# A change to a kernel

A Trainium2 kernel in raw Bass. Each change is traced through the code before it is run; then its result is given, and at the end why.

## The kernel

This version passes the check below. Parts that the changes do not touch are left out, as marked.

~~~python
from contextlib import ExitStack
import numpy as np
import concourse.bass as bass
from concourse import mybir
F32 = mybir.dt.float32
BF16 = mybir.dt.bfloat16
I32 = mybir.dt.int32
ALU = mybir.AluOpType
ACT = mybir.ActivationFunctionType
AX = mybir.AxisListType.X
P = 128
B, SQ, D = 8, 256, 256
HEADS, HD = 16, 16
IMG, CTX = 257, 1601
TXT = CTX - IMG
NT_ALL = -(-CTX // P)
NT_SHORT = 4
SHORT_LEN = NT_SHORT * P - IMG
MIXED = IMG // P
S_ALL = NT_ALL + 1
QT = SQ // P
TOK = B * SQ
NTOK = TOK // P
SPLIT = 6 * HD
EXTRA = P - SPLIT
# ... lines 26 to 28 left out
EXPERTS, SLOTS, RANK, TOPK = 8, 8, 8, 6
INTER, SHARED = 176, 352
I2 = INTER - P
E_ALL = EXPERTS * SLOTS
CH = 512
NCH = TOK // CH
CT = CH // P
EPS_LN, EPS_RMS = 1e-5, 1e-6
MAGIC = 0x5F3759DF
W1C = 4 * P
# ... lines 39 to 46 stand in the diff
    "sg_done", "h_done", "d_full", "dw_done", "y_full", "y_done",
)
class Chain:
    def __init__(self, eng, sem):
        self.eng, self.sem, self.n = eng, sem, 0
    def did(self, ins):
        ins.then_inc(self.sem, 1)
        self.n += 1
        return self.n
    def need(self, n):
        self.eng.wait_ge(self.sem, n)
    def link(self, ins):
        self.need(self.did(ins))
def clear(nc, sems):
    with nc.Block() as block:
        @block.gpsimd
        def _(pool):
            for s in sems:
                pool.sem_clear(s)
def rsqrt(dve, c, y, v, t):
# ... lines 67 to 73 stand in the diff
def spread(ap, at, n):
    ap = ap.unsqueeze(at)
    shape = list(ap.shape)
    shape[at] = n
    return ap.broadcast_to(shape)
def attention(nc, g, NT, tag):
    S = NT + 1
    chunks = [list(range(c, min(c + 4, NT))) for c in range(0, NT, 4)]
    NC = len(chunks)
    kind = [0 if k < MIXED else 1 if k == MIXED else 2 for k in range(NT)]
    W = NT * P
    bank, x1 = g["bank"], g["x1"]
    with ExitStack() as ctx:
        def sb(n, s, d=F32):
            return ctx.enter_context(nc.sbuf_tensor(f"{n}_{tag}", s, d))
        sems = []
        def sem(n):
            sems.append(g["sems"][n])
            return sems[-1]
        PREFETCH = int(NT == NT_SHORT)
        double = lambda n, s, d=F32: [sb(f"{n}_{j}", s, d) for j in range(1 + PREFETCH)]
        KT = double("KT", [P, HEADS, W], BF16)
        QX = double("QX", [P, HEADS, SQ], BF16)
        Vx = double("Vx", [P, S, HEADS, 2 * HD])
        Kst = sb("Kst", [P, 4 * HEADS, SPLIT], BF16)
        Qst = sb("Qst", [P, QT * HEADS, SPLIT], BF16)
        M6 = sb("M6", [P, QT * HEADS, EXTRA], BF16)
        KV = sb("KV", [P, NT, 2 * D])
        xn = sb("xn", [P, QT, D])
# ... lines 103 to 111 stand in the diff
        mx = sb("mx", [P, QT * HEADS, 2])
        mxt = sb("mxt", [P, QT * HEADS, NC])
        PT = sb("PT", [P, 1 + PREFETCH, GRP, 4, SQ])
        PB = PT.shape[1]
        ctxT = (double("ctxT", [P, S, 2, P]) if PREFETCH else
                [PT[:].rearrange("p a i k n -> p (a i k n)")[:, 0:S * 2 * P].rearrange("p (s k n) -> p s k n", s=S, k=2)])
        Osb = sb("Osb", [P, 2 * SQ])
        rden = sb("rden", [P, 4, GRP])
        att = sb("att", [P, QT, D]) if NT == NT_SHORT else xn
        at1 = sb("at1", [P, QT, GRP, HD])
        at2 = sb("at2", [P, QT, GRP, HD])
        attT = sb("attT", [P, 2, SQ]) if NT == NT_SHORT else xnT
# ... lines 124 to 129 stand in the diff
            flag = sctx.enter_context(nc.sbuf_tensor(f"flag_{tag}", [P, 1], F32))
            with nc.Block() as block:
                @block.sync
                def _(sp):
                    sp.dma_start(krow[SPLIT:P, :], g["key_rows"][:, 0:W]).then_inc(loaded, 16)
                    if PREFETCH:
                        sp.dma_start(ctxT[0][:], g["ctxT"][0, :, 0:S * 2 * P].rearrange("p (s k n) -> p s k n", s=S, k=2)
                                     ).then_inc(ctx_once, 16)
                        sp.wait_ge(ctx_once, 16)
# ... lines 139 to 160 stand in the diff
                                                    g["vmask"][:, s:s + 1], None, ALU.add))
                    c.did(dve.scalar_tensor_tensor(kz[:], g["is_txt"][:, 0:NT], flag[:, 0:1],
                                                   g["is_img"][:, 0:NT], ALU.mult, ALU.add))
# ... lines 164 to 178 stand in the diff
        m5_full, m5_free = sem("bank5_full"), sem("bank5_free")
# ... lines 180 to 193 stand in the diff
            if j >= 2:
                eng.wait_ge(free[j % 2], j // 2)
            return bank(6 + j % 2)
        def see(eng, u):
            j = at[u]
            eng.wait_ge(full[j % 2], j // 2 + 1)
            return bank(6 + j % 2)
        def copied(eng, u):
            j = at[u]
            eng.wait_ge(free[j % 2], j // 2 + 1)
        def load_keys(sp, b, par):
            sp.dma_start(ctxT[par][:, :, :, :], g["ctxT"][bass.ds(b, 1), :, 0:S * 2 * P]
                         .rearrange("o p (s k n) -> p (o s) k n", s=S, k=2)).then_inc(ctx_in, 16)
        def parts_of(ci):
            n = QT if ci < 0 else len(chunks[ci])
            st = Qst if ci < 0 else Kst
            src = (q[:] if ci < 0 else KV[:, chunks[ci][0]:chunks[ci][0] + n, 0:D]).rearrange("p t (h d) -> p t h d", d=HD)
            rows = st[:, 0:n * HEADS, :].rearrange("p a (j d) -> p a j d", d=HD)
            return n, src, lambda j: rows[:, :, j, :].rearrange("p (t h) d -> p t h d", h=HEADS)
        def step(front=None, back=None, ahead=None):
            if front:
                fb, fp = front
            if back:
                bb, bp = back
            with nc.Block() as block:
                @block.sync
                def _(sp):
# ... lines 221 to 227 left out
                    if loads:
                        sp.wait_ge(ctx_in, 16 * loads)
                @block.gpsimd
                def _(pool):
                    if not front:
                        return
                    cp = lambda o, i: pool.tensor_scalar(o, i, 1.0, 0.0, ALU.mult, ALU.add)
                    for k in range(NT):
                        copied(pool, ("kv", k))
                        v = KV[:, k, D:2 * D].rearrange("p (h d) -> p h d", d=HD)
                        for s in ([k] if k < MIXED else [k, k + 1] if k == MIXED else [k + 1]):
                            pool.tensor_scalar(Vx[fp][:, s, :, 0:HD], v, g["vmask"][:, s:s + 1], 0.0, ALU.mult, ALU.add)
# ... lines 240 to 248 stand in the diff
                def _(act):
                    def square(i, src):
# ... lines 251 to 272 stand in the diff
                        act.activation(KT[fp][0:SPLIT, 2 * hp:2 * hp + 2, ci * 4 * P:ci * 4 * P + w],
                                       see(act, u).bitcast(BF16)[0:SPLIT, 0:2 * w].rearrange("p (h n) -> p h n", h=2),
                                       ACT.Copy).then_inc(free[at[u] % 2], 1)
                    def exponentials(n):
                        unit, i = n // GRP, n % GRP
                        ci = unit % NC
                        if i == 0 and unit >= PB:
                            act.wait_ge(p_used, unit - PB + 1)
                        act.wait_ge(st_full, n + 1)
                        w = len(chunks[ci]) * SQ
                        act.activation(PT[:, unit % PB, i, 0:len(chunks[ci]), :].rearrange("p k n -> p (k n)"),
                                       g["pair"](n % 2)[:, 0:w], ACT.Exp).then_inc(st_free, 1)
                    def copy_sums(gr):
                        act.wait_ge(p_used, (gr + 1) * NC)
                        if gr:
                            act.wait_ge(m5_full, gr)
                        act.activation(Osb[:], bank(4), ACT.Copy).then_inc(o_copied, 1)
                    def exponential_units(lo, hi):
                        for n in range(lo * NC, hi * NC):
                            exponentials(n)
                            if n % (GRP * NC) == 1 and n > GRP * NC:
                                copy_sums(n // (GRP * NC) - 1)
# ... lines 295 to 310 stand in the diff
                        exponential_units(10, 12)
                    if front:
                        first_parts(0)
                    if back:
                        exponential_units(12, 16)
                        copy_sums(3)
                    if front:
                        for ci in range(NC):
                            if ci:
                                first_parts(ci)
                            for hp in range(HEADS // 2):
                                key_rows(ci, hp)
                        o = see(act, ("mt",)).bitcast(BF16)
                        for i in range(2):
                            act.activation(QX[fp][SPLIT:P, i:HEADS:GRP, :],
                                           o[EXTRA * i:EXTRA * (i + 1), :].rearrange("p (a n) -> p a n", a=GRP), ACT.Copy)
                @block.vector
# ... lines 328 to 354 stand in the diff
                        rsqrt(dve, c, rs[:], ms[:], tmp[:])
                        c.did(dve.tensor_scalar(rs[:, 0:QT], rs[:, 0:QT], float(HD) ** -0.5, None, ALU.mult))
                        c.link(dve.tensor_tensor(rs[:, QT:QT + NT], rs[:, QT:QT + NT], kz[:], ALU.mult))
                        for i in range(QT):
                            ins = dve.scalar_tensor_tensor(q[:, i, :], q[:, i, :], rs[:, i:i + 1], g["gq"][:],
                                                           ALU.mult, ALU.mult)
                        ins.then_inc(qn_done, 1)
                        for k in range(NT):
                            ins = dve.scalar_tensor_tensor(KV[:, k, 0:D], KV[:, k, 0:D], rs[:, QT + k:QT + k + 1],
                                                           g["gk"][:, kind[k], :], ALU.mult, ALU.mult)
                        ins.then_inc(kn_done, 1)
# ... lines 366 to 376 stand in the diff
                        u = ("qt", hq)
                        dve.tensor_copy(QX[fp][0:SPLIT, 4 * hq:4 * hq + 4, :],
# ... lines 379 to 399 stand in the diff
                            dst = M6[:, :, 1 + j:5 + j:3]
                            ins = dve.tensor_copy(dst, mx[:])
                            c.link(ins) if j < 2 else ins.then_inc(m_done, 1)
                            if j < 2:
                                c.link(dve.tensor_tensor(mx[:], mx[:], dst, ALU.subtract))
                        o = see(dve, ("mt",)).bitcast(BF16)
                        for i in range(2, GRP):
                            ins = dve.tensor_copy(QX[fp][SPLIT:P, i:HEADS:GRP, :],
                                                  o[EXTRA * i:EXTRA * (i + 1), :].rearrange("p (a n) -> p a n", a=GRP))
                        ins.then_inc(free[at[("mt",)] % 2], 1)
# ... lines 410 to 423 left out
                        c.did(dve.tensor_tensor(xs, xs, spread(g["bo"][:], 1, QT), ALU.add))
# ... lines 425 to 427 left out
                    def output():
                        xs = x1[:, bass.ds(bb * QT, QT), :]
                        dve.wait_ge(m5_full, 6)
                        dve.tensor_tensor(xs, bank(5).rearrange("p (t n) -> p t n", t=QT), xs, ALU.add).then_inc(m5_free, 1)
# ... lines 432 to 469 left out
                def _(pe):
                    def project_keys(k):
                        o = take(pe, ("kv", k))
                        todo = [(s, w, kk) for s, w in ([(k, 0)] if k < MIXED else [(k, 0), (k + 1, 1)] if k == MIXED else
                                                        [(k + 1, 1)]) for kk in range(2)]
                        for n, (s, w, kk) in enumerate(todo):
                            ins = pe.matmul(o, ctxT[fp][:, s, kk, :], g["wkv"][:, w, kk, :],
                                            start=(n == 0), stop=(n == len(todo) - 1))
                        ins.then_inc(full[at[("kv", k)] % 2], 1)
                    def query_columns():
                        pe.wait_ge(xn_done, 1)
                        o = take(pe, ("xn",))
                        for k in range(2):
                            for i in range(QT):
                                ins = pe.transpose(o[:, k * SQ + i * P:k * SQ + (i + 1) * P], xn[:, i, k * P:(k + 1) * P], idf[:])
                        ins.then_inc(full[at[("xn",)] % 2], 1)
                    def project_queries():
                        o = take(pe, ("q",))
                        copied(pe, ("xn",))
                        for i in range(QT):
                            for k in range(2):
                                ins = pe.matmul(o[:, i * D:(i + 1) * D], xnT[:, k, i * P:(i + 1) * P], g["wq"][:, k, :],
# ... lines 492 to 499 stand in the diff
                        o = take(pe, u).bitcast(BF16)
                        for i in range(4):
                            for kk in range(QT):
                                ins = pe.transpose(o[0:SPLIT, (i * QT + kk) * P:(i * QT + kk + 1) * P],
                                                   Qst[:, kk * HEADS + 4 * hq + i, :], idb[:])
                        ins.then_inc(full[at[u] % 2], 1)
                    def key_rows(ci, hp):
                        n = len(chunks[ci])
                        u = ("kt", ci, hp)
                        o = take(pe, u).bitcast(BF16)
                        for i in range(2):
                            for kk in range(n):
                                ins = pe.transpose(o[0:SPLIT, (i * n + kk) * P:(i * n + kk + 1) * P],
                                                   Kst[:, kk * HEADS + 2 * hp + i, :], idb[:])
# ... lines 514 to 526 stand in the diff
                        for a in range(GRP):
                            for qt in range(QT):
                                ins = pe.transpose(o[:, (a * QT + qt) * P:(a * QT + qt + 1) * P],
                                                   M6[:, qt * HEADS + GRP * a:qt * HEADS + GRP * (a + 1), :]
                                                   .rearrange("p h e -> p (h e)"), idb[:])
                        ins.then_inc(full[at[("mt",)] % 2], 1)
                    def scores(n):
                        unit, i = n // GRP, n % GRP
                        h = unit // NC * GRP + i
                        if n >= 2:
                            pe.wait_ge(st_free, n - 1)
                        for kk, k in enumerate(chunks[unit % NC]):
                            ins = pe.matmul(g["pair"](n % 2)[:, kk * SQ:(kk + 1) * SQ],
# ... lines 540 to 562 left out
                    def score_units(lo, hi):
                        for n in range(lo * NC, hi * NC):
                            scores(n)
                            if n % GRP == 1 and n > GRP:
                                values(n // GRP - 1)
                            if n % (GRP * NC) == 3 and n > GRP * NC:
                                sums_to_tokens(n // (GRP * NC) - 1)
                    def output_rows():
                        pe.wait_ge(att_done, HEADS // GRP)
# ... lines 572 to 577 left out
                    def output():
                        pe.wait_ge(m5_free, 5)
                        for i in range(QT):
                            for k in range(2):
                                ins = pe.matmul(bank(5)[:, i * D:(i + 1) * D], attT[:, k, i * P:(i + 1) * P], g["wo"][:, k, :],
                                                start=(k == 0), stop=(k == 1))
                        ins.then_inc(m5_full, 1)
                    if front:
                        if PREFETCH == 0:
                            pe.wait_ge(ctx_in, 16)
# ... lines 588 to 611 stand in the diff
                        three_parts(-1)
                        for hq in range(2):
                            query_rows(hq)
                    if back:
                        score_units(12, 14)
                    if front:
                        for hq in range(2, HEADS // 4):
                            query_rows(hq)
                    if back:
                        score_units(14, 16)
                        values(HEADS // GRP * NC - 1)
                    for ci in range(NC if front else 0):
# ... lines 624 to 644 left out
        if PREFETCH:
            step(front=(0, 0), ahead=(1, 1))
            clear(nc, sems)
            with nc.Fori(0, B // 2 - 1) as pair:
                b = pair * 2
                step(front=(b + 1, 1), back=(b, 0), ahead=(b + 2, 0))
                clear(nc, sems)
                step(front=(b + 2, 0), back=(b + 1, 1), ahead=(b + 3, 1))
                clear(nc, sems)
            step(front=(B - 1, 1), back=(B - 2, 0))
            clear(nc, sems)
            step(back=(B - 1, 1))
            clear(nc, sems)
        else:
            with nc.Fori(0, B) as b:
                step(front=(b, 0))
                clear(nc, sems)
                step(back=(b, 0))
                clear(nc, sems)
def routing(nc, g, ctx0):
    bank, x1, xT = g["bank"], g["x1"], g["xT"]
    with ExitStack() as ctx:
        def sb(n, s, d=F32):
            return ctx.enter_context(nc.sbuf_tensor(n, s, d))
        sems = []
        def sem(n):
            sems.append(g["sems"][n])
            return sems[-1]
        bn = sb("r_bn", [P, CT, 6])
        mv = sb("r_mv", [P, CT, 2])
# ... lines 675 to 677 left out
        xn = sb("r_xn", [P, CT, D])
# ... lines 679 to 696 left out
        w_in, dvc = sem("r_w_in"), sem("r_dvc")
        with nc.Block() as block:
            @block.sync
            def _(sp):
# ... lines 701 to 703 left out
            def _(dve):
# ... lines 705 to 709 left out
        clear(nc, sems)
        pe_s, ac = sem("r_pe"), sem("r_ac")
        xn_d, xT_d, e_in, wd_d = sem("r_xn"), sem("r_xT"), sem("r_exp_in"), sem("r_wd")
        wdT_d, pk_d, wT_d, out_d = sem("r_wdT"), sem("r_packed"), sem("r_wT"), sem("r_out")
        with nc.Fori(0, NCH) as ch:
            with nc.Block() as block:
                @block.vector
                def _(dve):
                    c = Chain(dve, dvc)
                    xin = lambda i: x1[:, bass.ds(ch * CT + i, 1), :].rearrange("p o d -> p (o d)")
# ... lines 720 to 738 left out
                    dve.tensor_tensor(sc_, lg, m1[:].broadcast_to([P, CT, E_ALL]), ALU.subtract).then_inc(e_in, 1)
# ... lines 740 to 749 left out
                    dve.tensor_tensor(left[:], sc[:], left[:], ALU.subtract).then_inc(wd_d, 1)
# ... lines 751 to 757 left out
                    dve.tensor_tensor(fm[:], fm[:], m8[:].broadcast_to([P, CT * EXPERTS, SLOTS]),
                                      ALU.subtract).then_inc(e_in, 1)
# ... lines 760 to 764 left out
                    dve.tensor_tensor(pk[:].rearrange("p t (e k) -> p t e k", k=SLOTS),
                                      fm[:].rearrange("p (t e) k -> p t e k", t=CT),
                                      s8[:].rearrange("p (t e) o -> p t e o", t=CT).broadcast_to([P, CT, EXPERTS, SLOTS]),
                                      ALU.mult).then_inc(pk_d, 1)
# ... lines 769 to 774 left out
                    dve.tensor_tensor(parts[:, 2, :], left_w[:], parts[:, 1, :], ALU.subtract).then_inc(wT_d, 1)
                @block.scalar
                def _(act):
# ... lines 778 to 784 left out
                def _(pe):
# ... lines 786 to 810 left out
                def _(sp):
                    sp.wait_ge(wT_d, 1)
                    sp.dma_start(g["w_dram"][0:E_ALL, bass.ds(ch * CH, CH)], wTs[:]).then_inc(out_d, 16)
# ... lines 814 to 818 left out
            clear(nc, sems)
def experts(nc, g):
    bank, x1, xT = g["bank"], g["x1"], g["xT"]
    with ExitStack() as ctx:
        def sb(n, s, d=F32):
            return ctx.enter_context(nc.sbuf_tensor(n, s, d))
        sems = []
        def sem(n):
            sems.append(g["sems"][n])
            return sems[-1]
# ... lines 829 to 840 left out
        part = sb("part", [P, W1C], BF16)
# ... lines 842 to 849 left out
        w_in = [sem("w_in_a"), sem("w_in_b")]
        sh_in, dvc = sem("sh_in"), sem("e_dvc")
        wm_full, wm_read, wm_done, q_done = sem("wm_full"), sem("wm_read"), sem("wm_done"), sem("qb_done")
        a_full, aw_done, g_full = sem("a_full"), sem("aw_done"), sem("g_full")
        sg_done, h_done = sem("sg_done"), sem("h_done")
        d_full, dw_done, y_full, y_done = sem("d_full"), sem("dw_done"), sem("y_full"), sem("y_done")
        def load(sp, f, j):
# ... lines 857 to 863 left out
            for s in range(2):
                sp.dma_start(WB[j][s * E_ALL:(s + 1) * E_ALL, :],
                             spread(g["w_dram"][bass.ds(f * SLOTS, SLOTS), :], 1, RANK)).then_inc(w_in[j], 16)
# ... lines 867 to 872 left out
        with nc.Block() as block:
            @block.sync
            def _(sp):
# ... lines 876 to 883 left out
            def _(pool):
# ... lines 885 to 888 left out
            def _(pe):
# ... lines 890 to 915 left out
            def _(act):
# ... lines 917 to 923 left out
            def _(dve):
# ... lines 925 to 931 left out
                for ch in range(NCH):
# ... lines 933 to 936 left out
                    dve.tensor_tensor(xs, xs, g["pair"](3), ALU.add).then_inc(y_done, 1)
        clear(nc, sems)
        with nc.Block() as block:
            @block.sync
            def _(sp):
                load(sp, 0, 0)
                sp.wait_ge(w_in[0], LOADS)
        clear(nc, sems)
# ... lines 945 to 948 left out
        with nc.Fori(0, EXPERTS // 2) as pair:
            with nc.Block() as block:
                @block.sync
                def _(sp):
# ... lines 953 to 959 left out
                def _(pool):
                    for j in range(2):
# ... lines 962 to 964 left out
                        pool.tensor_tensor(QB[j][:], QB[j][:], QS[j][:], ALU.mult).then_inc(q_done, 1)
                        pool.wait_ge(q_done, 2 * j + 1)
                        pool.tensor_tensor(DW[j][64:P, 1, :], DW[j][64:P, 1, :], DS[j][64:P, :], ALU.mult).then_inc(q_done, 1)
                @block.tensor
                def _(pe):
# ... lines 970 to 1039 left out
                def _(act):
# ... lines 1041 to 1047 left out
                def _(dve):
# ... lines 1049 to 1066 left out
                    def hidden(n):
                        dve.wait_ge(sg_done, 2 * n + 1)
                        dve.tensor_tensor(hh[n % 2][:, 0, :], out_bank(n, U), sg[:, 0, :], ALU.mult).then_inc(h_done, 1)
                        dve.wait_ge(sg_done, 2 * n + 2)
                        dve.tensor_tensor(hh[n % 2][0:I2, 1, :], out_bank(n, BOTH)[64:64 + I2, :], sg[64:64 + I2, 1, :],
                                          ALU.mult).then_inc(h_done, 1)
                    def weigh_down(n):
                        dve.wait_ge(d_full, n + 1)
                        dve.tensor_tensor(hh[n % 2][64:P, 1, :], bank(A)[64:P, :],
                                          WB[n // NCH][64:P, n % NCH * CH:(n % NCH + 1) * CH], ALU.mult).then_inc(dw_done, 1)
                    def add(n, half):
# ... lines 1078 to 1107 left out
            clear(nc, sems)
def build(nc, a, out):
    g = dict(a)
    with ExitStack() as ctx:
        def sb(n, s, d=F32):
            return ctx.enter_context(nc.sbuf_tensor(n, s, d))
        psum = ctx.enter_context(nc.psum_tensor("psum", [P, 8, 512], F32))
        g["bank"] = lambda n: psum[:, n, :]
        g["pair"] = lambda n: psum[:, 2 * n:2 * n + 2, :].rearrange("p a n -> p (a n)")
        g["w_dram"] = nc.dram_tensor("w_dram", (E_ALL + SLOTS, TOK), F32).ap()
        g["wp_dram"] = nc.dram_tensor("wp_dram", (EXPERTS + 1, 3, SLOTS, TOK), BF16).ap()
        g["sems"] = {n: ctx.enter_context(nc.semaphore(n)) for n in SEMAPHORES}
# ... lines 1120 to 1126 stand in the diff
            bq, gq, bo = ab("bq", [P, D]), ab("gq", [P, D]), ab("bo", [P, D])
            bkv, gk = ab("bkv", [P, 3, 2 * D]), ab("gk", [P, 3, D])
            vmask, is_img, is_txt = ab("vmask", [P, S_ALL]), ab("is_img", [P, NT_ALL]), ab("is_txt", [P, NT_ALL])
            ln, isfew = ab("ln", [P, 1], I32), ab("isfew", [P, 1], I32)
            lf, lg = ab("lf", [P, 1]), ab("lg", [P, 1])
            pairs = [(idf[:], a["ident"]), (row[:], a["row_no"]), (wq[:], a["wqT"]), (wkv[:], a["wkvT"]), (wo[:], a["woT"]),
# ... lines 1133 to 1145 stand in the diff
                    sp.dma_start(bkv[0:1, 1, :], a["bkv"][0:1]).then_inc(stored, 16)
                    sp.dma_start(gk[0:1, 1, :], a["gk"][0:1]).then_inc(stored, 16)
# ... lines 1148 to 1162 stand in the diff
                attention(nc, g, NT_SHORT, "few")
            with nc.Else():
                attention(nc, g, NT_ALL, "all")
        with ExitStack() as ectx:
            g["xT"] = ectx.enter_context(nc.sbuf_tensor("xT", [P, 2, TOK], F32))
            g["sums"] = ectx.enter_context(nc.sbuf_tensor("sums", [P, NTOK, EXPERTS], F32))
            routing(nc, g, ctx)
            experts(nc, g)
        with nc.Block() as block:
            @block.sync
            def _(sp):
                sp.dma_start(out.rearrange("b (t p) d -> p (b t) d", p=P), g["x1"][:]).then_inc(stored, 16)
                sp.wait_ge(stored, 16)
def lay_out(i):
# ... lines 1177 to 1182 left out
    for k in range(NT_ALL):
        part = c[:, :, k * P:(k + 1) * P]
# ... lines 1185 to 1190 left out
    L = "L0_xattn_"
    o["wqT"], o["woT"] = halves(f(L + "Wq")), halves(f(L + "Wo"))
    wkv = np.stack([np.concatenate([f(L + "Wk_img"), f(L + "Wv_img")], 1), np.concatenate([f(L + "Wk"), f(L + "Wv")], 1)])
# ... lines 1194 to 1222 left out
    for t, (a, _) in enumerate(TERMS):
# ... lines 1224 to 1260 left out
~~~

## The check

Each version is built for the chip and then run in the instruction-level simulator with its race detector on. The run must end, and the outputs must be finite and agree with the reference within bounds. A version can fail by a data race, a semaphore race, a deadlock, NaN or inf, wrong values, a read of memory that it has not written, or a refusal by the build. The simulator fills memory that was never written with NaN and refuses most reads of bytes that still belong to an earlier tile.

## Change 1, to the kernel above

~~~diff
--- before.py
+++ after.py
@@ -39,8 +39,8 @@
 TERMS = ((0, 0), (0, 1), (0, 2), (1, 0), (1, 1), (2, 0))
 SH_T = [(0, P), (P, P), (2 * P, SHARED - 2 * P)]
 SEMAPHORES = (
-    "dvc", "acc", "loaded", "ctx_once", "bank6_full", "bank7_full", "bank6_free", "bank7_free", "ctx_in",
-    "xn_done", "kn_done", "qn_done", "k1_done", "k2_done", "k3_done", "r1_done", "r2_done",
+    "dvc", "acc", "loaded", "ctx_once", "v_zero", "mask_ready", "bank6_full", "bank7_full", "bank6_free", "bank7_free", "ctx_in",
+    "xn_done", "kn_done", "qn_done", "max_full", "max_free", "k1_done", "k2_done", "k3_done", "r1_done", "r2_done",
     "m_done", "bank5_full", "bank5_free", "st_full", "st_free", "p_used", "o_copied", "att_done", "r_w_in",
     "r_dvc", "r_pe", "r_ac", "r_xn", "r_xT", "r_exp_in", "r_wd", "r_wdT", "r_packed", "r_wT", "r_out", "w_in_a",
     "w_in_b", "sh_in", "e_dvc", "wm_full", "wm_read", "wm_done", "qb_done", "a_full", "aw_done", "g_full",
@@ -67,7 +67,7 @@
     vi, yi = v.bitcast(I32), y.bitcast(I32)
     c.link(dve.tensor_scalar(yi, vi, 1, None, ALU.logical_shift_right))
     c.link(dve.tensor_scalar(yi, yi, -1.0, float(MAGIC), ALU.mult, ALU.add))
-    for _ in range(4):
+    for _ in range(3):
         c.link(dve.scalar_tensor_tensor(t, v, -0.5, y, ALU.mult, ALU.mult))
         c.link(dve.tensor_tensor(t, t, y, ALU.mult))
         c.link(dve.scalar_tensor_tensor(y, t, 1.5, y, ALU.add, ALU.mult))
@@ -103,9 +103,7 @@
         xnT = sb("xnT", [P, 2, SQ])
         q = sb("q", [P, QT, D])
         junk = sb("junk", [P, D])
-        bn = sb("bn", [P, QT, 6])
-        mv = sb("mv", [P, QT, 2])
-        vr, rx, tx = [sb(n, [P, QT]) for n in ("vr", "rx", "tx")]
+        ln_b = sb("ln_b", [P, QT, 2])
         ms = sb("ms", [P, QT + NT])
         rs = sb("rs", [P, QT + NT])
         tmp = sb("tmp", [P, QT + NT])
@@ -124,6 +122,7 @@
         kz = sb("kz", [P, NT])
         idf, idb = g["idf"], g["idb"]
         dvc, acc, loaded, ctx_once = sem("dvc"), sem("acc"), sem("loaded"), sem("ctx_once")
+        v_zero, mask_ready = sem("v_zero"), sem("mask_ready")
         with ExitStack() as sctx:
             krow = KV[:].rearrange("p k n -> p (k n)")[:, 0:W]
             lenf = sctx.enter_context(nc.sbuf_tensor(f"lenf_{tag}", [P, 1], F32))
@@ -139,22 +138,29 @@
                 @block.scalar
                 def _(act):
                     act.wait_ge(loaded, 16)
+                    if PREFETCH:
+                        act.wait_ge(mask_ready, 1)
+                        act.activation(KT[1][SPLIT:P, :, :], spread(krow[SPLIT:P, :], 1, HEADS), ACT.Copy)
                 @block.tensor
                 def _(pe):
                     pe.wait_ge(loaded, 16)
                 @block.gpsimd
                 def _(pool):
+                    for t in Vx:
+                        ins = pool.memset(t[:], 0.0)
+                    ins.then_inc(v_zero, 1)
                     pool.wait_ge(loaded, 16)
                 @block.vector
                 def _(dve):
                     c = Chain(dve, dvc)
-                    for t in QX + [M6] + Vx:
+                    for t in QX + [M6]:
                         c.did(dve.memset(t[:], 0.0))
                     c.link(dve.tensor_copy(lenf[:], g["len"][:]))
                     c.link(dve.tensor_scalar(flag[:], lenf[:], 1.0, None, ALU.is_ge))
                     c.did(dve.memset(M6[:, :, 0:1], 1.0))
                     for t in QX:
                         c.did(dve.memset(t[SPLIT:SPLIT + 1, :, :], 1.0))
+                    dve.wait_ge(v_zero, 1)
                     for t in Vx:
                         for s in range(S):
                             c.did(dve.tensor_scalar(t[:, s, :, HD:2 * HD], t[:, s, :, HD:2 * HD],
@@ -164,15 +170,16 @@
                     dve.wait_ge(loaded, 16)
                     m = krow[SPLIT:SPLIT + 1, :]
                     c.link(dve.tensor_scalar(m, m, lenf[SPLIT:SPLIT + 1, 0:1], NEG, ALU.is_ge, ALU.mult))
-                    c.link(dve.tensor_scalar(m, m, flag[SPLIT:SPLIT + 1, 0:1], None, ALU.mult))
-                    for t in KT:
-                        c.link(dve.tensor_copy(t[SPLIT:P, :, :], spread(krow[SPLIT:P, :], 1, HEADS)))
+                    dve.tensor_scalar(m, m, flag[SPLIT:SPLIT + 1, 0:1], None, ALU.mult).then_inc(mask_ready, 1)
+                    dve.wait_ge(mask_ready, 1)
+                    dve.tensor_copy(KT[0][SPLIT:P, :, :], spread(krow[SPLIT:P, :], 1, HEADS))
             clear(nc, sems)
         full = [sem("bank6_full"), sem("bank7_full")]
         free = [sem("bank6_free"), sem("bank7_free")]
         ctx_in = sem("ctx_in")
         xn_done = sem("xn_done")
         kn_done, qn_done = sem("kn_done"), sem("qn_done")
+        max_full, max_free = sem("max_full"), sem("max_free")
         k1_done, k2_done, k3_done = sem("k1_done"), sem("k2_done"), sem("k3_done")
         r1_done, r2_done = sem("r1_done"), sem("r2_done")
         m_done = sem("m_done")
@@ -180,14 +187,8 @@
         st_full, st_free = sem("st_full"), sem("st_free")
         p_used, o_copied = sem("p_used"), sem("o_copied")
         att_done = sem("att_done")
-        uses = [("kv", k) for k in range(NT)] + [("xn",), ("q",)] + [("qt", hq) for hq in range(HEADS // 4)]
-        for ci in range(NC):
-            for hp in range(HEADS // 2 + 1):
-                if hp < HEADS // 2:
-                    uses += [("kt", ci, hp)]
-                if hp:
-                    uses += [("max", h, qt, ci) for h in (2 * hp - 2, 2 * hp - 1) for qt in range(QT)]
-        uses += [("mt",)]
+        uses = [("xn",), ("q",)] + [("kv", k) for k in range(NT)] + [("qt", hq) for hq in range(HEADS // 4)]
+        uses += [("kt", ci, hp) for ci in range(NC) for hp in range(HEADS // 2)] + [("mt",)]
         at = {u: j for j, u in enumerate(uses)}
         def take(eng, u):
             j = at[u]
@@ -240,9 +241,9 @@
                     for ci in range(-1, NC):
                         n, src, part = parts_of(ci)
                         pool.wait_ge(r1_done, ci + 2)
-                        for j in ([1, 4] if ci < 0 else [3, 4]):
-                            ins = cp(part(j), src)
-                        ins.then_inc(k2_done, 1)
+                        cp(part(4), src).then_inc(k2_done, 1)
+                        pool.wait_ge(k2_done, 2 * (ci + 1) + 1)
+                        cp(part(1 if ci < 0 else 3), part(4)).then_inc(k2_done, 1)
                         pool.wait_ge(r2_done, ci + 2)
                         cp(part(2 if ci < 0 else 5), src).then_inc(k3_done, 1)
                 @block.scalar
@@ -251,22 +252,23 @@
                         act.activation(junk[:], src, ACT.Square, accum_out=ms[:, i:i + 1]).then_inc(acc, 1)
                     def squares_of_keys(k):
                         copied(act, ("kv", k))
-                        if k:
-                            act.wait_ge(acc, k)
+                        act.wait_ge(acc, QT + k)
                         square(QT + k, KV[:, k, 0:D])
                     def squares_of_queries():
                         copied(act, ("q",))
                         for i in range(QT):
-                            act.wait_ge(acc, NT + i)
+                            if i:
+                                act.wait_ge(acc, i)
                             square(i, q[:, i, :])
                     def first_parts(ci):
                         n, src, part = parts_of(ci)
                         act.wait_ge(qn_done if ci < 0 else kn_done, 1)
                         if ci > 0:
                             see(act, ("kt", ci - 1, HEADS // 2 - 1))
-                        for j in ([0, 3, 5] if ci < 0 else [0, 1, 2]):
-                            ins = act.activation(part(j), src, ACT.Copy)
-                        ins.then_inc(k1_done, 1)
+                        act.activation(part(0), src, ACT.Copy).then_inc(k1_done, 1)
+                        act.wait_ge(k1_done, 3 * (ci + 1) + 1)
+                        for j in ([3, 5] if ci < 0 else [1, 2]):
+                            act.activation(part(j), part(0), ACT.Copy).then_inc(k1_done, 1)
                     def key_rows(ci, hp):
                         w = len(chunks[ci]) * P
                         u = ("kt", ci, hp)
@@ -295,16 +297,16 @@
                     if back:
                         exponential_units(0, 4)
                     if front:
-                        squares_of_keys(0)
-                        squares_of_keys(1)
+                        squares_of_queries()
                     if back:
                         exponential_units(4, 6)
                     if front:
-                        for k in range(2, NT):
+                        for k in range(NT):
                             squares_of_keys(k)
-                        squares_of_queries()
-                    if back:
-                        exponential_units(6, 10)
+                            if back and k == 1:
+                                exponential_units(6, 8)
+                    if back:
+                        exponential_units(8, 10)
                     if front:
                         first_parts(-1)
                     if back:
@@ -328,27 +330,19 @@
                 def _(dve):
                     c = Chain(dve, dvc)
                     def norm_queries():
-                        xin = lambda i: x1[:, bass.ds(fb * QT + i, 1), :].rearrange("p o d -> p (o d)")
+                        c.link(dve.tensor_copy(ln_b[:], g["x_norm"][:, bass.ds(fb * QT, QT), :]))
                         for i in range(QT):
-                            c.did(dve.bn_stats(bn[:, i, :], xin(i)))
-                        c.need(c.n)
-                        for i in range(QT):
-                            c.did(dve.bn_aggr(mv[:, i, :], bn[:, i, :]))
-                        c.need(c.n)
-                        c.link(dve.tensor_scalar(vr[:], mv[:, :, 1], EPS_LN, None, ALU.add))
-                        rsqrt(dve, c, rx[:], vr[:], tx[:])
-                        for i in range(QT):
-                            ins = dve.tensor_scalar(xn[:, i, :], xin(i), mv[:, i, 0:1], rx[:, i:i + 1],
-                                                    ALU.subtract, ALU.mult)
+                            ins = dve.tensor_scalar(xn[:, i, :], x1[:, bass.ds(fb * QT + i, 1), :].rearrange("p o d -> p (o d)"),
+                                                    ln_b[:, i, 0:1], ln_b[:, i, 1:2], ALU.subtract, ALU.mult)
                         ins.then_inc(xn_done, 1)
                     def biases():
-                        for k in range(NT):
-                            dve.tensor_tensor(KV[:, k, :], see(dve, ("kv", k)), g["bkv"][:, kind[k], :],
-                                              ALU.add).then_inc(free[at[("kv", k)] % 2], 1)
                         dve.tensor_copy(xnT[:].rearrange("p k n -> p (k n)"), see(dve, ("xn",))
                                         ).then_inc(free[at[("xn",)] % 2], 1)
                         dve.tensor_tensor(q[:], see(dve, ("q",)).rearrange("p (t n) -> p t n", t=QT),
                                           spread(g["bq"][:], 1, QT), ALU.add).then_inc(free[at[("q",)] % 2], 1)
+                        for k in range(NT):
+                            dve.tensor_tensor(KV[:, k, :], see(dve, ("kv", k)), g["bkv"][:, kind[k], :],
+                                              ALU.add).then_inc(free[at[("kv", k)] % 2], 1)
                     def rms_norm():
                         dve.wait_ge(acc, QT + NT)
                         c.link(dve.tensor_scalar(ms[:], ms[:], 1.0 / D, EPS_RMS, ALU.mult, ALU.add))
@@ -366,11 +360,11 @@
                     def first_rest(ci):
                         n, src, part = parts_of(ci)
                         dve.wait_ge(qn_done if ci < 0 else kn_done, 1)
-                        dve.wait_ge(k1_done, ci + 2)
+                        dve.wait_ge(k1_done, 3 * (ci + 1) + 1)
                         dve.tensor_tensor(src, src, part(0), ALU.subtract).then_inc(r1_done, 1)
                     def second_rest(ci):
                         n, src, part = parts_of(ci)
-                        dve.wait_ge(k2_done, ci + 2)
+                        dve.wait_ge(k2_done, 2 * (ci + 1) + 1)
                         dve.wait_ge(r1_done, ci + 2)
                         dve.tensor_tensor(src, src, part(4), ALU.subtract).then_inc(r2_done, 1)
                     def query_rows(hq):
@@ -379,21 +373,20 @@
                                         see(dve, u).bitcast(BF16)[0:SPLIT, :].rearrange("p (h n) -> p h n", h=4)
                                         ).then_inc(free[at[u] % 2], 1)
                     def maxima(ci, hp):
+                        w = len(chunks[ci]) * P
                         for h in (2 * hp, 2 * hp + 1):
-                            for qt in range(QT):
-                                s_ = see(dve, ("max", h, qt, ci))
-                                col = qt * HEADS + h
-                                w = len(chunks[ci]) * P
-                                lo = 0
-                                if ci == 0:
-                                    c.did(dve.tensor_reduce(mx[:, col, 0:1], s_[:, 0:IMG], AX, ALU.max))
-                                    lo = IMG
-                                dve.tensor_reduce(mxt[:, col, ci:ci + 1], s_[:, lo:w], AX, ALU.max).then_inc(
-                                    free[at[("max", h, qt, ci)] % 2], 1)
+                            n = ci * HEADS + h
+                            dve.wait_ge(max_full, n + 1)
+                            s_ = g["pair"](n % 2).rearrange("p (t n) -> p t n", t=QT)
+                            lo = 0
+                            if ci == 0:
+                                c.did(dve.tensor_reduce(mx[:, h:QT * HEADS:HEADS, 0:1], s_[:, :, 0:IMG], AX, ALU.max))
+                                lo = IMG
+                            dve.tensor_reduce(mxt[:, h:QT * HEADS:HEADS, ci:ci + 1], s_[:, :, lo:w], AX, ALU.max
+                                              ).then_inc(max_free, 1)
                     def minus_maxima():
                         c.need(c.n)
-                        for u in uses[-3:-1]:
-                            copied(dve, u)
+                        dve.wait_ge(max_free, NC * HEADS)
                         c.link(dve.tensor_reduce(mx[:, :, 1:2], mxt[:], AX, ALU.max))
                         c.link(dve.tensor_scalar(mx[:], mx[:], -1.0, None, ALU.mult))
                         for j in range(3):
@@ -492,8 +485,8 @@
                                                 start=(k == 0), stop=(k == 1))
                         ins.then_inc(full[at[("q",)] % 2], 1)
                     def three_parts(ci):
-                        pe.wait_ge(k1_done, ci + 2)
-                        pe.wait_ge(k2_done, ci + 2)
+                        pe.wait_ge(k1_done, 3 * (ci + 2))
+                        pe.wait_ge(k2_done, 2 * (ci + 2))
                         pe.wait_ge(k3_done, ci + 2)
                     def query_rows(hq):
                         u = ("qt", hq)
@@ -514,13 +507,16 @@
                         ins.then_inc(full[at[u] % 2], 1)
                     def maxima(ci, hp):
                         copied(pe, ("kt", ci, hp))
+                        w = len(chunks[ci]) * P
                         for h in (2 * hp, 2 * hp + 1):
+                            n = ci * HEADS + h
+                            if n >= 2:
+                                pe.wait_ge(max_free, n - 1)
                             for qt in range(QT):
-                                u = ("max", h, qt, ci)
-                                w = len(chunks[ci]) * P
-                                pe.matmul(take(pe, u)[:, 0:w], QX[fp][0:SPLIT + 1, h, qt * P:(qt + 1) * P],
-                                          KT[fp][0:SPLIT + 1, h, ci * 4 * P:ci * 4 * P + w], start=True, stop=True
-                                          ).then_inc(full[at[u] % 2], 1)
+                                ins = pe.matmul(g["pair"](n % 2)[:, qt * 2 * SQ:qt * 2 * SQ + w],
+                                                QX[fp][0:SPLIT + 1, h, qt * P:(qt + 1) * P],
+                                                KT[fp][0:SPLIT + 1, h, ci * 4 * P:ci * 4 * P + w], start=True, stop=True)
+                            ins.then_inc(max_full, 1)
                     def maxima_rows():
                         pe.wait_ge(m_done, 1)
                         o = take(pe, ("mt",)).bitcast(BF16)
@@ -588,24 +584,22 @@
                     if back:
                         score_units(0, 2)
                     if front:
+                        query_columns()
+                    if back:
+                        score_units(2, 4)
+                    if front:
+                        project_queries()
                         project_keys(0)
                     if back:
-                        score_units(2, 3)
+                        score_units(4, 6)
                     if front:
                         project_keys(1)
-                    if back:
-                        score_units(3, 6)
-                    if front:
-                        for k in range(2, NT):
+                        project_keys(2)
+                    if back:
+                        score_units(6, 8)
+                    if front:
+                        for k in range(3, NT):
                             project_keys(k)
-                    if back:
-                        score_units(6, 7)
-                    if front:
-                        query_columns()
-                    if back:
-                        score_units(7, 8)
-                    if front:
-                        project_queries()
                     if back:
                         score_units(8, 12)
                     if front:
@@ -1120,7 +1114,7 @@
         g["x1"] = sb("x1", [P, NTOK, D])
         idf, idb, row = sb("idf", [P, P]), sb("idb", [P, P], BF16), sb("row", [P, 1])
         g.update(idf=idf, idb=idb, row=row)
-        loaded, cast, stored = [ctx.enter_context(nc.semaphore(n)) for n in ("c_loaded", "c_cast", "stored")]
+        loaded, cast, stored, x_in = [ctx.enter_context(nc.semaphore(n)) for n in ("c_loaded", "c_cast", "stored", "x_in")]
         with ExitStack() as actx:
             ab = lambda n, s, d=F32: actx.enter_context(nc.sbuf_tensor(n, s, d))
             wq, wkv, wo = ab("wq", [P, 2, D]), ab("wkv", [P, 2, 2, 2 * D]), ab("wo", [P, 2, D])
@@ -1133,13 +1127,16 @@
                      (bq[:], a["bq"].partition_broadcast(P)), (gq[:], a["gq"].partition_broadcast(P)),
                      (bo[:], a["bo"].partition_broadcast(P)), (vmask[:], a["vmask"]), (is_img[:], a["is_img"]),
                      (is_txt[:], a["is_txt"]), (ln[:], a["lens"].partition_broadcast(P))]
-            pairs.append((g["x1"][:], a["x"].rearrange("b (t p) d -> p (b t) d", p=P)))
             for k, (lo, hi, which) in enumerate(((0, P, 0), (0, P, 1), (0, P, 1))):
                 pairs.append((bkv[:, k, :], a["bkv"][which].partition_broadcast(P)))
                 pairs.append((gk[:, k, :], a["gk"][which].partition_broadcast(P)))
+            x_norm = ab("x_norm", [P, NTOK, 2])
+            bn, vr, tx = ab("bn", [P, NTOK, 6]), ab("vr", [P, NTOK]), ab("tx", [P, NTOK])
+            rx = ab("rx", [P, NTOK])
             with nc.Block() as block:
                 @block.sync
                 def _(sp):
+                    sp.dma_start(g["x1"][:], a["x"].rearrange("b (t p) d -> p (b t) d", p=P)).then_inc(x_in, 16)
                     for dst, src in pairs:
                         sp.dma_start(dst, src).then_inc(loaded, 16)
                     sp.wait_ge(loaded, 16 * len(pairs))
@@ -1148,15 +1145,25 @@
                     sp.wait_ge(stored, 32)
                 @block.vector
                 def _(dve):
+                    c = Chain(dve, cast)
+                    dve.wait_ge(x_in, 16)
+                    for t in range(NTOK):
+                        c.did(dve.bn_stats(bn[:, t, :], g["x1"][:, t, :]))
+                    c.need(c.n)
+                    for t in range(NTOK):
+                        c.did(dve.bn_aggr(x_norm[:, t, :], bn[:, t, :]))
+                    c.need(c.n)
+                    c.link(dve.tensor_scalar(vr[:], x_norm[:, :, 1], EPS_LN, None, ALU.add))
+                    rsqrt(dve, c, rx[:], vr[:], tx[:])
+                    c.did(dve.tensor_copy(x_norm[:, :, 1], rx[:]))
                     dve.wait_ge(loaded, 16 * len(pairs))
-                    c = Chain(dve, cast)
                     c.did(dve.tensor_copy(idb[:], idf[:]))
                     c.link(dve.tensor_copy(lf[:], ln[:]))
                     c.link(dve.tensor_scalar(lg[:], lf[:], 1.0, None, ALU.is_ge))
                     c.link(dve.tensor_scalar(lf[:], lf[:], float(SHORT_LEN), None, ALU.is_le))
                     c.link(dve.tensor_tensor(isfew[:], lf[:], lg[:], ALU.mult))
-            clear(nc, [loaded, cast, stored])
-            g.update(wq=wq, wkv=wkv, wo=wo, bq=bq, gq=gq, bo=bo, bkv=bkv, gk=gk, vmask=vmask, is_img=is_img,
+            clear(nc, [loaded, cast, stored, x_in])
+            g.update(x_norm=x_norm, wq=wq, wkv=wkv, wo=wo, bq=bq, gq=gq, bo=bo, bkv=bkv, gk=gk, vmask=vmask, is_img=is_img,
                      is_txt=is_txt, len=ln)
             few = nc.values_load(isfew[0:1, 0:1], min_val=0, max_val=1)
             with nc.If(few > 0):
~~~

### Trace

1. Hunks in order.
- `SEMAPHORES` gains `v_zero`, `mask_ready`, `max_full`, `max_free`.
- `rsqrt` runs 3 steps, not 4.
- `bn, mv, vr, rx, tx` leave attention and `ln_b` [P,2,2] enters.
- Setup: Pool zeroes `Vx`. ACT fills `KT[1]` rows 96..127, DVE fills `KT[0]`.
- `uses`: order becomes xn, q, kv, qt, kt, mt, and the `max` units leave banks 6/7.
- Pool and ACT part copies now copy from part(4) and part(0). `k2_done` counts 2 per chunk, `k1_done` 3.
- Squares: queries precede keys on `acc`.
- DVE norm reads `x_norm`, and biases are reordered.
- Maxima use `pair(n % 2)`, banks 0..3.
- PE projections are reordered.
- `build` adds `x_in`, `x_norm`, `bn`, `vr`, `tx`, `rx`.

2. `rsqrt`. Are three steps enough? The magic start is off by about 3.4 %. Newton steps give about 1.8e-3, 5e-6, then below fp32 rounding. The fourth step only polished the last bit.

3. Setup zeroing. The last `pool.memset` increments `v_zero`, and DVE waits for 1 before its in-place add of `vmask`. With two `Vx` tiles, does the last memset cover the first? Each Pool core serves its own 16 partitions in sequence, and the instruction completes when all eight have finished, so the first memset is done too. `QX + [M6]` stay on DVE, and the `c.link` on `lenf` and `flag` precedes their second writes.

4. Mask rows. DVE writes `m` (partition 96 of `krow`), increments `mask_ready`, waits for 1, and writes `KT[0]`. ACT waits `loaded` 16 and `mask_ready` 1, then writes `KT[1]`. Both only read `krow`, and the destinations are distinct. `KT[1]` exists only when `PREFETCH` is 1, and the ACT line sits under `if PREFETCH`. The Block ends before `clear`, so no wait on `mask_ready` is still open when it is zeroed.

5. Banks 6/7, NT=4. Indices: xn 0, q 1, kv 2..5, qt 6..9, kt 10..17, mt 18. PE takes xn, then q (no wait). kv0 waits `free[0]` >= 1, the xn copy by DVE. kv1 waits `free[1]` >= 1, the q add. kt0 at j=10 waits `free[0]` >= 5: xn, kv0, kv2, qt0, qt2. That matches. The mt unit waits `free[0]` >= 9, which adds kt0, 2, 4, 6. Each bank's next increment needs the next take, so DVE and ACT increments cannot swap. DVE `biases` consumes xn, q, kv in the same order.

6. `acc`. Query squares: i=0 has no wait, i=1 waits 1. Keys wait 2+k: 2, 3, 4, 5. `rms_norm` waits 6. The WAW on `junk` is held by those waits. `square(0..1)` and `square(QT+k)` fill all columns of `ms`.

7. ACT parts. ci=-1: part(0) increments `k1_done` to 1, ACT waits 3*0+1=1, then two copies make 3. `first_rest` waits 1 and subtracts part(0) from `src`. Is ACT still reading `src`? No: its later copies read part(0), which DVE only reads. ci=0: first wait 4, total 6. `three_parts` waits 3*(ci+2): 3, 6; last chunk of the long case, ci=3: 15. The counts agree.

8. Pool parts. After `r1_done`, part(4) makes `k2_done` 1; Pool waits 1; the copy part(4) to part(1) makes 2. `second_rest` waits 1 and rewrites `src`, whose old value Pool no longer reads. The second-level bf16 value is identical in both slots, since copying bf16 is exact. ci=3: waits 9, total 10, PE waits 10. Reuse of `Kst` for ci>0 is held by ACT's `see` of the previous chunk's last kt unit; `r1_done` then carries that order to Pool.

9. Maxima on banks 0..3. n = ci*16+h. n=0 goes to banks 0,1; n=1 to 2,3; n=2 waits `max_free` >= 1, the read of n=0; the short case's last, n=15, waits 14; the long case's n=63 waits 62. DVE waits `max_full` n+1. qt*2*SQ is 0 or 512, so each matmul stays in one bank. The rearranged view is [P,2,512], and `h:32:16` names columns h and h+16, which is the old `qt * HEADS + h`. The last long chunk has w=128, and only 0:128 is read. Both reduces are VectorE reads with 4-byte operands.

10. Does ci=0's first reduce, which increments only `dvc`, finish before PE overwrites the pair? The second reduce follows it on VectorE, a strict FIFO engine, and frees the pair. Its read is earlier in that stream. `minus_maxima` uses `c.need(c.n)` for `mx` and `max_free` NC*HEADS for `mxt`.

11. Collision of maxima with the back's scores, same pairs. In a combined step ACT's `exponentials(14)` and `(15)` read pairs 0 and 1. PE issues `score_units(14, 16)`, then `values(3)`, and only then maxima. The wait inside `values` is left out; it consumes `PT`, whose only completion signal is `st_free`, so all 16 exponentials must be awaited there. The printed end of ACT's stream has no later read of banks 0..3; `copy_sums(3)` reads bank 4. `output` writes bank 5, and its waits on m5 5 and 6 count the hidden token rows as bank 5 uses. Other DVE and PE ordering after line 624 is left out.

12. Deadlock in the combined step. PE: scores 0,1; xn; 2,3; q, kv0; 4,5; kv1, kv2; 6,7; kv3; 8..11. ACT: exp 0..3; q squares; exp 4,5; keys 0,1; exp 6,7; keys 2,3; exp 8,9. q needs scores(3), hence `st_free` 2: available. kv1 follows scores(5), needing `st_free` 4: available from exp 0..3. `values(0)` at n=5 precedes `copy_sums(0)`, which needs `p_used` 1. scores(6) needs 5, given by exp 4. scores(8) needs 7, given by exp 6, which sits after key 1 (kv1 already issued). The chain always advances. The DVE call order is left out, but xn, q and kv0..3 still all come before scores 8.

13. LN statistics. DVE waits `x_in` 16, the full DMA count, before `bn_stats`; `c.need` follows each loop. `vr` reads the variance, `rsqrt` ends linked, and then the variance slot takes `rx`. All 16 tokens are covered. In attention `ln_b` copies token tiles fb*2..fb*2+1 and is linked before use as [P,1] fp32 scalars. Is `x1` of fb altered before this? The back updates only bb, a lower batch whose norm has already been taken, so the statistics remain valid.

14. Space, long case. Attention: KT 53248, QX 8192, Vx 28672, Kst 12288, Qst 6144, M6 2048, KV 26624, PT 16384, the rest about 11400; about 165000. Globals about 41900. Added 704, plus 16, minus 88. Near 207500 against about 212,800, so it fits. `x_norm` lives in `actx`, around attention.

15. Weighing. No fault was found. The riskiest new access is maxima's write to `pair(0)` after the back's exponentials; `values(HEADS // GRP * NC - 1)` before the maxima loop closes it. Remaining doubt lies in hidden DVE and PE order. The forecast is that the version should pass.

Verdict before the run: it passes the check (chance of passing: 84 in 100).

### Result

The version deadlocked.

~~~text
DeadlockException: Deadlock detected!
simulate(): machine quiescent with 35 timeline(s) still parked — deadlock:
  core 0 I-3164: parked on SemWait { wait: SyncWait { sync_type: semaphore, id: 124, ant_name: Some("st_full"), wait_mode: sem_ge_imm, wait_value: Some(9), wait_reg: None }, receive_overhead_ns: 8 }
  core 0 I-3199: parked on SemWait { wait: SyncWait { sync_type: semaphore, id: 122, ant_name: Some("bank5_full"), wait_mode: sem_ge_imm, wait_value: Some(2), wait_reg: None }, receive_overhead_ns: 7 }
[cut]
~~~

## Trying a fix

The message, which is cut, shows `st_full` awaited at 9 and, on another timeline, `bank5_full` at 2. With NC = 1, 9 is the wait of `exponentials(8)`; in the long case the `st_full` wait at that place is for 33. Change 1 put `exponential_units(6, 8)` inside the key loop under `if front:`. The closing `step(back=(B - 1, 1))` has no front, so ACT runs exponentials 0 to 5 and jumps to 8. `st_free` stays at 6, while PE's `scores(8)` waits for 7 and `st_full` stays at 8. Group 1's sums, due at n = 11, never reach bank 5; the second wait is likely VectorE's for them. The repair must issue units 6 and 7 whenever `back` is set, still after key square 1 in combined steps. The other printed unit ranges cover 0 to 16 without front.

~~~diff
--- before.py
+++ after.py
@@ -302,8 +302,11 @@
                         exponential_units(4, 6)
                     if front:
-                        for k in range(NT):
+                        for k in range(2):
                             squares_of_keys(k)
-                            if back and k == 1:
-                                exponential_units(6, 8)
+                    if back:
+                        exponential_units(6, 8)
+                    if front:
+                        for k in range(2, NT):
+                            squares_of_keys(k)
                     if back:
                         exponential_units(8, 10)
~~~

In a back-only step ACT now runs exponentials 0 to 15 in order, so `st_free` reaches 7 for `scores(8)` and 16 in all. In combined steps ACT's instruction order is unchanged, and the parked step follows those, so they have already run to their end. The long case's back-only step is mended by the same lines. No space or semaphore count is added. What remains is a fault in the later routing or in the final comparison, which the deadlock could have hidden; that risk is small. Chance of passing: 91 in 100.

The patched version passed the check.

The run confirms the cause: with units 6 and 7 issued whenever `back` is set, the closing step ends and the outputs agree. The patch cures the fault, adds no wait and gives up nothing of the change, since ACT's order in combined steps stays as it was. The same lines mend the long case's `step(back=(b, 0))`, which this deadlock did not exercise, and the patched version was not run on a chip.

## Why change 1 failed

The rule comes from the code: from n = 2 on, `scores(n)` needs the `st_free` count n - 1, which only earlier exponentials supply, so every step with a back must issue the exponentials that the scores wait for, units 6 and 7 among them. Before the change, `exponential_units(6, 10)` stood under a plain `if back:`. A chip would hang too, because the Trainium skill's page "Debugging Trainium Hangs" names unsatisfiable semaphore waits as a cause (not run).

The trace in hindsight. Step 12 went wrong by what it left out. It was headed "Deadlock in the combined step", listed ACT as "exp 4,5; keys 0,1; exp 6,7; keys 2,3; exp 8,9", and stated "The chain always advances". That list is true only with both front and back. The printed driver ends the short path with `step(back=(B - 1, 1))`, and the long path calls `step(back=(b, 0))` for every batch. Writing down ACT's units for such a step shows the gap at once.

Step 1 had already passed over this hunk: its list names the reordered squares and PE projections but not the split of `exponential_units(6, 10)`. Step 15's forecast was false as a result, and so was its claim that the remaining doubt lay in hidden DVE and PE order: the gap stands in ACT's printed lines.

Step 11 is not touched by the fault. It treats the combined step, where all 16 exponentials are issued, and a back-only step runs no maxima. Its claim that "all 16 exponentials must be awaited" is an inference about an unprinted part of `values`.

Recounted, the `free`, `k1_done`, `k2_done` and `max_free` values in steps 5, 7, 8 and 9 hold. The space total in step 14 rests partly on unprinted sizes. Step 13's "All 16 tokens" should read 16 tiles of 128 tokens each (`NTOK`); its finding that the statistics cover them all stands.

To carry over. When a change moves one role's work into another role's conditional block or loop, list the units that each engine runs for every way the driver calls the function, single-role calls included, and check that the ranges join with no gap.
